# A change to a kernel

A Trainium2 kernel in Tile for eight cores. Each change is traced through the code before it is run; then its result is given, and at the end why.

## The inputs

From the reference program:

~~~python
kernel_name = 'mk_adaln_d1_jaxref_r4_0fc955'
~~~

The reference program's inputs, by name, type and shape, before any split over the cores:

~~~text
L0_attn_x: bfloat16 [2, 2048, 256]
L0_attn_ln_w: bfloat16 [256]
L0_attn_ln_b: bfloat16 [256]
L0_attn_f_W_in: bfloat16 [1024, 256]
L0_attn_f_W_conv: bfloat16 [512, 4]
L0_attn_f_b_conv: bfloat16 [512]
L0_attn_f_W_x: bfloat16 [48, 512]
L0_attn_f_W_dt: bfloat16 [512, 16]
L0_attn_f_b_dt: bfloat16 [512]
L0_attn_f_A_log: bfloat16 [512, 16]
L0_attn_f_D: bfloat16 [512]
L0_attn_f_W_out: bfloat16 [256, 512]
L0_attn_b_W_in: bfloat16 [1024, 256]
L0_attn_b_W_conv: bfloat16 [512, 4]
L0_attn_b_b_conv: bfloat16 [512]
L0_attn_b_W_x: bfloat16 [48, 512]
L0_attn_b_W_dt: bfloat16 [512, 16]
L0_attn_b_b_dt: bfloat16 [512]
L0_attn_b_A_log: bfloat16 [512, 16]
L0_attn_b_D: bfloat16 [512]
L0_attn_b_W_out: bfloat16 [256, 512]
L0_ffn_gate_w: bfloat16 [8, 256]
L0_ffn_w1: bfloat16 [8, 256, 256]
L0_ffn_b1: bfloat16 [8, 256]
L0_ffn_w2: bfloat16 [8, 256, 256]
L0_ffn_b2: bfloat16 [8, 256]
L0_ffn_w3: bfloat16 [8, 256, 256]
L0_ffn_b3: bfloat16 [8, 256]
L0_ffn_sw1: bfloat16 [512, 256]
L0_ffn_sw2: bfloat16 [512, 256]
L0_ffn_sw3: bfloat16 [256, 512]
L0_c: bfloat16 [2, 256]
L0_wmod: bfloat16 [256, 1536]
~~~

## The kernel

This version passes the check below.

~~~python
import contextlib
import numpy as np
import concourse.bass as bass
import concourse.tile as tile
from concourse import mybir
F32 = mybir.dt.float32
BF16 = mybir.dt.bfloat16
AF = mybir.ActivationFunctionType
ALU = mybir.AluOpType
T, D, DI, NS, R = 2048, 256, 512, 8, 16
CH = 512
NCH = T // CH
EPS = 1e-5
def input_shard_spec():
    return {}
def _core_tables():
    eye = np.eye(128, dtype=np.float32)
    rev = eye[::-1].copy()
    tab = np.zeros((8, 128, 3 * 128 + 4), np.float32)
    for pid in range(8):
        dr, nh = (pid // 2) % 2, pid % 2
        tab[pid, :, 0:128] = rev if dr else eye
        tab[pid, :, 128:256] = eye * (1 - dr)
        tab[pid, :, 256:384] = eye * dr
        tab[pid, :, 384] = 1 - dr
        tab[pid, :, 385] = dr
        tab[pid, :, 386] = 1 - nh
    return tab
def kernel(tc, ins, outs):
    nc = tc.nc
    out = outs[0]
    xf = ins["L0_attn_x"][:, :, :].rearrange("b t d -> (b t) d")
    P = lambda d, n: ins["L0_attn_%s_%s" % (d, n)]
    G = lambda n: ins["L0_ffn_" + n]
    pid = nc.sync.partition_id()
    b_own = pid // 4
    dr = (pid // 2) % 2
    nh = pid % 2
    pid_v = nc.scalar.partition_id()
    dr_v = (pid_v // 2) % 2
    tab = nc.inline_tensor(_core_tables(), name="core_tab")
    eye_rev = np.concatenate([np.eye(128, dtype=np.float32), np.eye(128, dtype=np.float32)[::-1]], axis=1)
    cst = nc.inline_tensor(np.ascontiguousarray(eye_rev), name="eye_rev")
    ET = mybir.EngineType
    with contextlib.ExitStack() as es:
        cp = es.enter_context(tc.tile_pool(name="const", bufs=1))
        wk = es.enter_context(tc.tile_pool(name="work", bufs=2, reuse_waits="tile"))
        dp = es.enter_context(tc.tile_pool(name="dram", bufs=2, space=bass.MemoryType.DRAM))
        pm = es.enter_context(tc.tile_pool(name="pm", bufs=4, space=bass.MemoryType.PSUM))
        pb = es.enter_context(tc.tile_pool(name="pb", bufs=3, space=bass.MemoryType.PSUM))
        py = es.enter_context(tc.tile_pool(name="py", bufs=1, space=bass.MemoryType.PSUM))
        es.enter_context(tc.manual_schedule(engines={ET.PE, ET.Activation, ET.DVE, ET.Pool, ET.SP}))
        pro = tc.tile_pool(name="pro", bufs=1)
        pp = pro.__enter__()
        wide = [False]
        cnt = [0]
        def mm():
            if wide[0]:
                cnt[0] += 1
                if cnt[0] % 2:
                    return pb.tile([128, 512], F32, name="pd", tag="pd")
            return pm.tile([128, 512], F32, name="mm", tag="mm")
        xts = {}
        def load_x(c):
            xt = xts[c] = wk.tile([128, 4, 256], BF16, name="xt")
            for j in range(4):
                i = c * 4 + j
                off = b_own * T + i * 128 + dr * (1920 - 256 * i)
                nc.sync.dma_start(out=xt[:, j, :], in_=xf[bass.ds(off, 128), :])
        load_x(0)
        cT = pp.tile([128, 2, 3], BF16, name="cT")
        c_in = ins["L0_c"]
        for k in range(2):
            nc.scalar.dma_start(out=cT[:, k, 0:2], in_=c_in[:, k * 128:(k + 1) * 128].rearrange("b p -> p b"))
            nc.sync.dma_start(out=cT[:, k, 2:3], in_=c_in[bass.ds(b_own, 1), k * 128:(k + 1) * 128].rearrange("b p -> p b"))
        sel_f = pp.tile([128, 388], F32, name="sel_f")
        nc.sync.dma_start(out=sel_f[:], in_=tab[bass.ds(pid, 1), :, :].rearrange("o p f -> (o p) f"))
        wmod = pp.tile([128, 2, 1536], BF16, name="wmod")
        wm_in = ins["L0_wmod"][:, :].rearrange("(k p) f -> p k f", p=128)
        nc.scalar.dma_start(out=wmod[:, :, 0:512], in_=wm_in[:, :, 0:512])
        NV = 4 + 1 + 1 + 1 + NS
        vv, win, wxp, wdt, wou = {}, {}, {}, {}, {}
        r = lambda ap: ap.rearrange("(k p) f -> p k f", p=128)
        r1 = lambda ap: ap.rearrange("(k p o) -> p k o", p=128, o=1)
        for d in "fb":
            vv[d] = pp.tile([128, 4, NV], BF16, name="vec_" + d)
            win[d] = pp.tile([128, 8, 256], BF16, name="win_" + d)
            nc.scalar.dma_start(out=vv[d][:, :, 0:4], in_=r(P(d, "W_conv")[:, :]))
            nc.sync.dma_start(out=win[d][:, 0:4, :], in_=P(d, "W_in")[0:512, :].rearrange("(k p) f -> p k f", p=128))
        lnw = pp.tile([128, 2, 2], BF16, name="lnw")
        for i, n in enumerate(("ln_w", "ln_b")):
            nc.gpsimd.dma_start(out=lnw[:, :, i:i + 1], in_=ins["L0_attn_" + n][:].rearrange("(k p o) -> p k o", p=128, o=1))
        for d in "fb":
            t = vv[d]
            nc.gpsimd.dma_start(out=t[:, :, 4:5], in_=r1(P(d, "b_conv")[:]))
            wxp[d] = pp.tile([32, 512], BF16, name="wxp_" + d)
            nc.sync.dma_start(out=wxp[d][0:16, :], in_=P(d, "W_x")[0:16, :])
            nc.sync.dma_start(out=wxp[d][16:24, :], in_=P(d, "W_x")[bass.ds(nh * NS + 32, NS), :])
            nc.sync.dma_start(out=wxp[d][24:32, :], in_=P(d, "W_x")[bass.ds(nh * NS + 16, NS), :])
        for d in "fb":
            t = vv[d]
            wdt[d] = pp.tile([128, 4, 16], BF16, name="wdt_" + d)
            nc.gpsimd.dma_start(out=wdt[d][:], in_=P(d, "W_dt")[:, :].rearrange("(k p) f -> p k f", p=128))
            nc.sync.dma_start(out=t[:, :, 5:6], in_=r1(P(d, "b_dt")[:]))
            nc.sync.dma_start(out=t[:, :, 6:7], in_=r1(P(d, "D")[:]))
            nc.sync.dma_start(out=t[:, :, 7:7 + NS], in_=r(P(d, "A_log")[:, bass.ds(nh * NS, NS)]))
            wou[d] = pp.tile([128, 2, 512], BF16, name="wou_" + d)
        nc.sync.dma_start(out=wmod[:, :, 512:1536], in_=wm_in[:, :, 512:1536])
        for d in "fb":
            nc.sync.dma_start(out=win[d][:, 4:8, :], in_=P(d, "W_in")[512:1024, :].rearrange("(k p) f -> p k f", p=128))
        load_x(1)
        for d in "fb":
            nc.sync.dma_start(out=wou[d][:], in_=P(d, "W_out")[:, :].rearrange("(k p) f -> p k f", p=128))
        sel = pp.tile([128, 384], BF16, name="sel")
        perm_t = cp.tile([128, 128], BF16, name="perm")
        perm, S0, S1 = perm_t[:], sel[:, 128:256], sel[:, 256:384]
        m0, m1, h0 = sel_f[:, 384:385], sel_f[:, 385:386], sel_f[:, 386:387]
        er = cp.tile([128, 256], BF16, name="er")
        eye, rev = er[:, 0:128], er[:, 128:256]
        mhalf = cp.tile([128, 4], F32, name="mhalf")
        ones = ones_k = cp.tile([128, 512], BF16, name="ones")
        nc.vector.memset(ones[:], 1.0)
        warm = py.tile([128, 512], F32, name="warm", tag="yp")
        def warm_pe(n):
            for _ in range(n):
                nc.tensor.matmul(warm[:], ones[:, 0:128], ones[:], start=True, stop=True)
        warm_pe(12)
        nc.gpsimd.memset(mhalf[:], -0.5)
        nc.gpsimd.affine_select(eye, ones[:, 0:128], pattern=[[1, 128]], compare_op=ALU.is_equal, fill=0.0, base=0, channel_multiplier=-1)
        nc.gpsimd.affine_select(rev, ones[:, 0:128], pattern=[[1, 128]], compare_op=ALU.is_equal, fill=0.0, base=-127, channel_multiplier=1)
        cS = cp.tile([128, 2, 3], BF16, name="cS")
        nc.scalar.activation(cS[:], cT[:], AF.Silu)
        ps = mm()
        for k in range(2):
            nc.tensor.matmul(ps[:], cS[:, k, 2:3].to_broadcast([128, 128]), wmod[:, k, 0:512], start=(k == 0), stop=(k == 1))
        sa_o = cp.tile([128, 256], F32, name="sa_o")
        ca_o = cp.tile([128, 256], F32, name="ca_o")
        nc.scalar.activation(ca_o[:], ps[:, 256:512], AF.Identity, bias=1.0)
        nc.scalar.copy(sa_o[:], ps[:, 0:256])
        def ln_stats(src, n, tagp):
            st = wk.tile([128, n, 6], F32, name="st", tag="st" + tagp)
            mv = wk.tile([128, n, 2], F32, name="mv", tag="mv" + tagp)
            for j in range(n):
                nc.vector.bn_stats(st[:, j, :], src[:, j, :])
                nc.vector.bn_aggr(mv[:, j, :], st[:, j, :])
            ve = wk.tile([128, n], F32, name="ve", tag="ve" + tagp)
            rs = wk.tile([128, n], F32, name="rs", tag="rs" + tagp)
            nc.gpsimd.tensor_scalar(ve[:], mv[:, :, 1], EPS, None, op0=ALU.add)
            nc.gpsimd.tensor_tensor(rs[:], ve[:], mhalf[:, 0:n], op=ALU.pow)
            return mv, rs
        def ln_norm(dst, src, mv, rs, n, act=False):
            if act:
                nb = wk.tile([128, n], F32, name="nb")
                nc.gpsimd.tensor_tensor(nb[:], mv[:, :, 0], rs[:], op=ALU.mult)
                nc.gpsimd.tensor_scalar(nb[:], nb[:], -1.0, None, op0=ALU.mult)
                yield
                yield
                for j in range(n):
                    nc.scalar.activation(dst[:, j, :], src[:, j, :], AF.Identity, scale=rs[:, j:j + 1], bias=nb[:, j:j + 1])
                return
            for j in range(n):
                nc.vector.tensor_scalar(dst[:, j, :], src[:, j, :], mv[:, j, 0:1], rs[:, j:j + 1], op0=ALU.subtract, op1=ALU.mult)
        def bc4(t, n):
            return t[:].unsqueeze(1).to_broadcast([128, n, 256])
        vec = cp.tile([128, 4, NV], F32, name="vec")
        negA = cp.tile([128, 4, NS], F32, name="negA")
        dD = cp.tile([128, 4, 128], BF16, name="dD")
        lnwf = cp.tile([128, 2, 2], F32, name="lnwf")
        wxT = cp.tile([128, 2, 4, 512], BF16, name="wxT")
        wzT = cp.tile([128, 2, 512], BF16, name="wzT")
        wpT = cp.tile([128, 4, 136], BF16, name="wpT")
        wdT = cp.tile([128, 512], BF16, name="wdT")
        woT = cp.tile([128, 4, 256], BF16, name="woT")
        car = cp.tile([128, 4, NS], F32, name="car")
        snd = [cp.tile([128, 8, 256], BF16, name="snd%d" % i) for i in range(2)]
        def prep_conv():
            nc.vector.tensor_scalar(vec[:, :, 0:4], vv["f"][:, :, 0:4], m0, None, op0=ALU.mult)
            nc.vector.scalar_tensor_tensor(vec[:, :, 0:4], vv["b"][:, :, 0:4], m1, vec[:, :, 0:4], op0=ALU.mult, op1=ALU.add)
            nc.vector.tensor_copy(lnwf[:], lnw[:])
            dg = {}
            for j in range(4):
                for d in "fb":
                    t = pp.tile([128, 4, 128], BF16, name="dg_%s%d" % (d, j))
                    for k in range(4):
                        if j < 2:
                            nc.vector.tensor_scalar(t[:, k, :], S0 if d == "f" else S1, vec[:, k, j:j + 1], None, op0=ALU.mult)
                        else:
                            nc.scalar.mul(t[:, k, :], S0 if d == "f" else S1, vec[:, k, j:j + 1])
                    dg[d, j] = t
            def go():
                for j in range(4):
                    for i in range(2):
                        ps = mm()
                        for k in range(4):
                            for s, d in enumerate("fb"):
                                nc.tensor.matmul(ps[:, k * 128:(k + 1) * 128], win[d][:, k, i * 128:(i + 1) * 128], dg[d, j][:, k, :], start=(s == 0), stop=(s == 1))
                        if i:
                            nc.vector.tensor_copy(wxT[:, i, j, :], ps[:])
                        else:
                            nc.scalar.copy(wxT[:, i, j, :], ps[:])
            return go
        def prep_rest():
            nc.vector.tensor_scalar(vec[:, :, 4:NV], vv["f"][:, :, 4:NV], m0, None, op0=ALU.mult)
            nc.vector.scalar_tensor_tensor(vec[:, :, 4:NV], vv["b"][:, :, 4:NV], m1, vec[:, :, 4:NV], op0=ALU.mult, op1=ALU.add)
            ps = mm()
            for k in range(4):
                for s, d in enumerate("fb"):
                    nc.tensor.matmul(ps[:, k * 32:(k + 1) * 32], wxp[d][:, k * 128:(k + 1) * 128], (S0, S1)[s][0:32, 0:32], start=(s == 0), stop=(s == 1))
            nc.gpsimd.memset(wpT[:], 0.0)
            nc.vector.tensor_copy(wpT[:, :, 0:24], ps[:, 0:128].rearrange("p (k f) -> p k f", k=4)[:, :, 0:24])
            nc.vector.tensor_copy(wpT[:, :, 128:136], ps[:, 0:128].rearrange("p (k f) -> p k f", k=4)[:, :, 24:32])
            ps = mm()
            for k in range(4):
                for s, d in enumerate("fb"):
                    nc.tensor.matmul(ps[0:16, k * 128:(k + 1) * 128], wdt[d][:, k, :], (S0, S1)[s], start=(s == 0), stop=(s == 1))
            nc.gpsimd.memset(wdT[:], 0.0)
            nc.vector.tensor_copy(wdT[0:16, :], ps[0:16, :])
        def prep_z():
            for i in range(2):
                ps = mm()
                for k in range(4):
                    for s, d in enumerate("fb"):
                        nc.tensor.matmul(ps[:, k * 128:(k + 1) * 128], win[d][:, 4 + k, i * 128:(i + 1) * 128], (S0, S1)[s], start=(s == 0), stop=(s == 1))
                nc.scalar.copy(wzT[:, i, :], ps[:])
                yield
        def prep_out():
            Dh = cp.tile([128, 4, 1], F32, name="Dh")
            nc.gpsimd.tensor_scalar(Dh[:], vec[:, :, 6:7], h0, None, op0=ALU.mult)
            for k in range(4):
                nc.gpsimd.tensor_scalar(dD[:, k, :], eye, Dh[:, k, :], None, op0=ALU.mult)
        def prep_wo():
            for k in range(4):
                ps = mm()
                for i in range(2):
                    for s, d in enumerate("fb"):
                        nc.tensor.matmul(ps[:, i * 128:(i + 1) * 128], wou[d][:, i, k * 128:(k + 1) * 128], (S0, S1)[s], start=(s == 0), stop=(s == 1))
                nc.scalar.copy(woT[:, k, :], ps[:, 0:256])
                yield
        xnTs, fr = {}, {}
        def lnpart(c):
            xt = xts[c]
            hn = wk.tile([128, 4, 256], BF16, name="hn", bufs=1)
            h_ = wk.tile([128, 4, 256], BF16, name="h_", bufs=1)
            xnT = xnTs[c] = wk.tile([128, 2, 3 + CH], BF16, name="xnT", bufs=3)
            if c == 0:
                nc.gpsimd.memset(xnT[:, :, 0:3], 0.0)
            else:
                nc.gpsimd.tensor_copy(xnT[:, :, 0:3], xnTs[c - 1][:, :, CH:CH + 3])
            mv, rs = ln_stats(xt, 4, "a")
            yield
            yield "D"
            if c > 0:
                yield
            if c == 0:
                for j in range(4):
                    hf = wk.tile([128, 2, 256], F32, name="hf", bufs=1)[:, 0, :]
                    nc.vector.scalar_tensor_tensor(hf, xt[:, j, :], mv[:, j, 0:1], ca_o[:], op0=ALU.subtract, op1=ALU.mult)
                    nc.vector.scalar_tensor_tensor(h_[:, j, :], hf, rs[:, j:j + 1], sa_o[:], op0=ALU.mult, op1=ALU.add)
            else:
                yield from ln_norm(hn, xt, mv, rs, 4, act=True)
                yield
                for j in range(0, 4, 2):
                    hf = wk.tile([128, 2, 256], F32, name="hf", bufs=1)
                    nc.gpsimd.tensor_tensor(hf[:], hn[:, j:j + 2, :], bc4(ca_o, 2), op=ALU.mult)
                    yield
                    nc.gpsimd.tensor_tensor(h_[:, j:j + 2, :], hf[:], bc4(sa_o, 2), op=ALU.add)
                    yield
                yield
                yield
            mv, rs = ln_stats(h_, 4, "b")
            yield
            yield
            yield from ln_norm(hn, h_, mv, rs, 4, act=c > 0)
            yield
            for k in range(2):
                ps = mm()
                for j in range(4):
                    nc.tensor.matmul(ps[:, j * 128:(j + 1) * 128], hn[:, j, k * 128:(k + 1) * 128], perm, start=True, stop=True)
                nc.scalar.activation(xnT[:, k, 3:3 + CH], ps[:], AF.Identity, scale=lnwf[:, k, 0:1], bias=lnwf[:, k, 1:2])
                yield
        def front(c):
            f = fr[c] = {}
            xnT = xnTs[c]
            xc = f["xc"] = wk.tile([128, 4, CH], BF16, name="xc")
            sz = f["sz"] = wk.tile([128, 4, CH], BF16, name="sz")
            dt = f["dt"] = wk.tile([128, 4, CH], BF16, name="dt")
            dtu = wk.tile([128, 4, CH], BF16, name="dtu", bufs=1)
            uT = f["uT"] = wk.tile([128, 4, 512], BF16, name="uT")
            Cb = f["Cb"] = wk.tile([128, 8, CH], BF16, name="Cb")
            dbc = wk.tile([128, CH], BF16, name="dbc", bufs=1)
            BT = wk.tile([128, 32], BF16, name="BT")
            bcd = dp.tile([8, CH], BF16, name="bcd")
            dB = f["dB"] = []
            pxc = {}
            def conv(k, q):
                if q == 0:
                    pxc[k] = mm()
                for i in range(2):
                    nc.tensor.matmul(pxc[k][:], wxT[:, i, q, k * 128:(k + 1) * 128], xnT[:, i, q:q + CH], start=(q == 0 and i == 0), stop=(q == 3 and i == 1))
            def silu_x(k):
                nc.scalar.activation(xc[:, k, :], pxc.pop(k)[:], AF.Silu, bias=vec[:, k, 4:5])
            def zmm(k):
                ps = pxc[4 + k] = mm()
                for i in range(2):
                    nc.tensor.matmul(ps[:], wzT[:, i, k * 128:(k + 1) * 128], xnT[:, i, 3:3 + CH], start=(i == 0), stop=(i == 1))
            def silu_z(k):
                ps = pxc.pop(4 + k)
                nc.scalar.activation(sz[:, k, :], ps[:], AF.Silu)
            def xproj():
                ps = pxc["x"] = mm()
                for k in range(4):
                    nc.tensor.matmul(ps[:], wpT[:, k, 0:128], xc[:, k, :], start=(k == 0), stop=(k == 3))
            def xevac():
                nc.vector.tensor_copy(dbc[:], pxc.pop("x")[:])
                nc.sync.dma_start(out=bcd[:], in_=dbc[16:24, :])
                for g in range(2):
                    nc.sync.dma_start(out=Cb[:, g * 4:g * 4 + 4, :], in_=bcd[g * 4:g * 4 + 4, :].unsqueeze(0).to_broadcast([128, 4, CH]))
            def bproj():
                ps = pxc["b"] = mm()
                for j in range(4):
                    for k in range(4):
                        nc.tensor.matmul(ps[:, j * 8:(j + 1) * 8], xc[:, k, j * 128:(j + 1) * 128], wpT[:, k, 128:136], start=(k == 0), stop=(k == 3))
            def bevac():
                nc.vector.tensor_copy(BT[:], pxc.pop("b")[:, 0:32])
            def diag(j):
                t = wk.tile([128, NS, 128], BF16, name="diag", bufs=8)
                nc.gpsimd.affine_select(t[:], BT[:, j * 8:(j + 1) * 8].unsqueeze(2).to_broadcast([128, NS, 128]), pattern=[[0, NS], [1, 128]], compare_op=ALU.is_equal, fill=0.0, base=0, channel_multiplier=-1)
                dB.append(t)
            def dtproj(k):
                ps = mm()
                nc.tensor.matmul(ps[:], wdT[:, k * 128:(k + 1) * 128], dbc[:], start=True, stop=True)
                nc.scalar.activation(dt[:, k, :], ps[:], AF.Softplus, bias=vec[:, k, 5:6])
            def u(k, eng):
                eng.tensor_tensor(dtu[:, k, :], dt[:, k, :], xc[:, k, :], op=ALU.mult)
            def uTk(k):
                ps = mm()
                for j in range(4):
                    nc.tensor.matmul(ps[:, j * 128:(j + 1) * 128], dtu[:, k, j * 128:(j + 1) * 128], eye, start=True, stop=True)
                nc.scalar.copy(uT[:, :, k * 128:(k + 1) * 128], ps[:].rearrange("p (j f) -> p j f", j=4))
            if c == 0:
                for k in range(4):
                    for q in range(4):
                        conv(k, q)
                    silu_x(k)
                xproj()
                bproj()
                xevac()
                bevac()
                for j in range(4):
                    diag(j)
                for k in range(4):
                    dtproj(k)
                u(0, nc.vector)
                uTk(0)
                f["dt_ok"], f["uT_ok"] = True, 3
                yield "go"
                for k in range(1, 4):
                    u(k, nc.vector)
                    uTk(k)
                    yield
                yield "hold"
                for k in range(0, 4, 2):
                    zmm(k)
                    zmm(k + 1)
                    yield
                    silu_z(k)
                    silu_z(k + 1)
                yield "free"
                return
            for k in range(3):
                for q in range(4):
                    conv(k, q)
                    yield
            yield "hold"
            for k in range(3):
                silu_x(k)
            conv(3, 0)
            conv(3, 1)
            yield
            conv(3, 2)
            conv(3, 3)
            zmm(0)
            yield
            silu_x(3)
            silu_z(0)
            zmm(1)
            zmm(2)
            yield
            silu_z(1)
            silu_z(2)
            zmm(3)
            xproj()
            yield
            silu_z(3)
            bproj()
            xevac()
            yield
            bevac()
            for k in range(4):
                dtproj(k)
            f["dt_ok"] = True
            yield "free"
            for k in range(4):
                u(k, nc.gpsimd)
                yield
                diag(k)
                if k > 0:
                    uTk(k - 1)
                yield
            f["uT_ok"] = 2
            yield
            uTk(3)
            f["uT_ok"] = 3
            yield
        def run(g):
            for _ in g:
                pass
        modf = cp.tile([128, 2, 2, 256], F32, name="modf")
        modb = cp.tile([128, 4, 2, 256], BF16, name="modb")
        modr = {}
        for b in range(2):
            for i, n in enumerate(("ca", "cb")):
                modr[n, b] = modf[:, i, b, :]
            for i, n in enumerate(("sa", "ga", "sb", "gb")):
                modr[n, b] = modb[:, i, b, :]
        def mods():
            mrow = pp.tile([2, 6, 256], F32, name="mrow")
            mrb = pp.tile([2, 6, 256], BF16, name="mrb")
            for f in range(3):
                ps = mm()
                for k in range(2):
                    nc.tensor.matmul(ps[0:2, :], cS[:, k, 0:2], wmod[:, k, f * 512:(f + 1) * 512], start=(k == 0), stop=(k == 1))
                for i in range(2):
                    m = 2 * f + i
                    nc.scalar.activation(mrow[:, m, :], ps[0:2, i * 256:(i + 1) * 256], AF.Identity, bias=1.0 if m in (1, 4) else 0.0)
                yield
            g_ = mrow[:, 2:6:3, :]
            t1 = pp.tile([2, 2, 256], F32, name="t1")
            t2 = pp.tile([2, 2, 256], F32, name="t2")
            nc.vector.tensor_scalar(t1[:], g_, 0.0, 2.0, op0=ALU.is_ge, op1=ALU.mult)
            nc.vector.tensor_scalar(t1[:], t1[:], 1.0, None, op0=ALU.subtract)
            nc.vector.tensor_tensor(t2[:], g_, t1[:], op=ALU.mult)
            nc.vector.scalar_tensor_tensor(g_, t2[:], 0.25, t1[:], op0=ALU.max, op1=ALU.mult)
            yield
            nc.scalar.copy(mrb[:], mrow[:])
            mdf = dp.tile([2, 6, 256], F32, name="mdf")
            mdb = dp.tile([2, 6, 256], BF16, name="mdb")
            nc.sync.dma_start(out=mdf[:], in_=mrow[:])
            nc.sync.dma_start(out=mdb[:], in_=mrb[:])
            for i, m in enumerate((1, 4)):
                nc.sync.dma_start(out=modf[:, i, :, :], in_=mdf[:, m, :].unsqueeze(0).to_broadcast([128, 2, 256]))
            for i, m in enumerate((0, 2, 3, 5)):
                nc.sync.dma_start(out=modb[:, i, :, :], in_=mdb[:, m, :].unsqueeze(0).to_broadcast([128, 2, 256]))
            yield
        g0 = lnpart(0)
        while next(g0) != "D":
            pass
        nc.vector.tensor_copy(sel[:], sel_f[:, 0:384])
        nc.vector.tensor_copy(perm, sel_f[:, 0:128])
        pc = prep_conv()
        next(g0)
        pc()
        run(g0)
        prep_rest()
        g0 = front(0)
        l1 = lnpart(1)
        next(l1)
        next(l1)
        next(l1)
        for v in g0:
            if v == "go":
                break
        nc.scalar.activation(negA[:], vec[:, :, 7:7 + NS], AF.Exp)
        nc.vector.tensor_scalar(negA[:], negA[:], -1.0, None, op0=ALU.mult)
        prep_out()
        ffw, K = {}, {}
        def ffn_loads(fp):
            for n in ("w1", "w3", "w2"):
                ffw[n] = fp.tile([128, 2, 2048], BF16, name=n + "T")
                nc.sync.dma_start_transpose(out=ffw[n][:], in_=G(n)[:, :, :].rearrange("e r c -> (e r) c"))
            for n in ("sw1", "sw2"):
                ffw[n] = fp.tile([128, 2, 512], BF16, name=n + "T")
                nc.sync.dma_start_transpose(out=ffw[n][:], in_=G(n)[:, :])
            ffw["sw3"] = fp.tile([128, 4, 256], BF16, name="sw3T")
            nc.sync.dma_start_transpose(out=ffw["sw3"][:], in_=G("sw3")[:, :])
            K["b3d"] = fp.tile([128, 8, 256], BF16, name="b3d")
            nc.gpsimd.memset(K["b3d"][:], 0.0)
            K["e"] = fp.tile([128, 2, 8], F32, name="ebase")
            nc.gpsimd.memset(K["e"][:], float(np.e))
            K["msk"] = fp.tile([128, 2, 128], BF16, name="msk")
            nc.gpsimd.memset(K["msk"][:], 0.0)
            K["wgt"] = fp.tile([128, 2, 128], BF16, name="wgt")
            nc.gpsimd.memset(K["wgt"][:], 0.0)
            for e in range(8):
                nc.sync.dma_start(out=K["b3d"][e:e + 1, e, :], in_=G("b3")[e:e + 1, :])
            for rd in range(2):
                xd = K["xd", rd] = fp.tile([128, 2, 256], BF16, name="xd%d" % rd)
                for b in range(2):
                    if rd == 0:
                        off = b * T + 512 + pid * 128
                    else:
                        off = b * T + pid * 128 + b_own * 1024
                    nc.sync.dma_start(out=xd[:, b, :], in_=xf[bass.ds(off, 128), :])
        def ffn_prep(fp):
            bn = wk.tile([128, 4, 256], BF16, name="bn", tag="h_", bufs=1)
            for i, n in enumerate(("b1", "b2", "gate_w")):
                nc.sync.dma_start(out=bn[0:8, i, :], in_=G(n)[:, :])
            for _ in range(4):
                yield
            ps = mm()
            for i in range(3):
                for k in range(2):
                    nc.tensor.matmul(ps[:, (2 * i + k) * 8:(2 * i + k + 1) * 8], bn[0:8, i, k * 128:(k + 1) * 128], eye[0:8, 0:8], start=True, stop=True)
            K["b12"] = fp.tile([128, 4, 8], F32, name="b12")
            K["gwT"] = fp.tile([128, 2, 8], BF16, name="gwT")
            nc.scalar.copy(K["b12"][:], ps[:, 0:32].rearrange("p (k e) -> p k e", k=4))
            nc.scalar.copy(K["gwT"][:], ps[:, 32:48].rearrange("p (k e) -> p k e", k=2))
            yield
            for rd in range(2):
                xd = K["xd", rd]
                h1 = K["h1", rd] = fp.tile([128, 2, 256], F32, name="h1_%d" % rd)
                mv, rs = ln_stats(xd, 2, "f")
                yield
                yield
                yield
                yield from ln_norm(h1, xd, mv, rs, 2)
                yield
                for b in range(2):
                    nc.gpsimd.tensor_tensor(h1[:, b, :], h1[:, b, :], modr["ca", b], op=ALU.mult)
                    nc.gpsimd.tensor_tensor(h1[:, b, :], h1[:, b, :], modr["sa", b], op=ALU.add)
                    yield
        ALLC = [list(range(8))]
        def a2a(fp, rd):
            rcv = fp.tile([128, 8, 256], BF16, name="rcv", tag="rcv")
            with tc.collective(replica_groups=ALLC, shared_outs=[rcv[:]], sems=1) as cc:
                (rs_,) = cc.sems
                inc = cc.remote_dma_broadcast_einops(rcv[:], snd[rd][:], remote_sem=rs_, rearrange="R p S c -> S p R c")
                cc.wait_inc(rs_, inc, acquire=[rcv[:]])
            return rcv
        def ffn(fp, rd, rcv):
            xd, h1 = K["xd", rd], K["h1", rd]
            x1 = wk.tile([128, 2, 256], F32, name="x1", tag="hf", bufs=1)
            h2 = fp.tile([128, 2, 256], BF16, name="h2")
            for b in range(2):
                ps = mm()
                for i in range(4):
                    nc.tensor.matmul(ps[:, 0:256], rev if i >= 2 else eye, rcv[:, 4 * b + i, :], start=(i == 0), stop=(i == 3))
                nc.vector.scalar_tensor_tensor(h1[:, b, :], ps[:, 0:256], 0.5, h1[:, b, :], op0=ALU.mult, op1=ALU.add)
                nc.vector.tensor_tensor(h1[:, b, :], h1[:, b, :], modr["ga", b], op=ALU.mult)
                nc.vector.tensor_tensor(x1[:, b, :], xd[:, b, :], h1[:, b, :], op=ALU.add)
                yield
            mv, rs = ln_stats(x1, 2, "f")
            yield
            yield
            yield from ln_norm(h1, x1, mv, rs, 2)
            for b in range(2):
                nc.vector.tensor_tensor(h1[:, b, :], h1[:, b, :], modr["cb", b], op=ALU.mult)
                nc.vector.tensor_tensor(h2[:, b, :], h1[:, b, :], modr["sb", b], op=ALU.add)
            yield
            h2T = fp.tile([128, 2, 256], BF16, name="h2T")
            ps = mm()
            for k in range(2):
                for b in range(2):
                    nc.tensor.matmul(ps[:, k * 256 + b * 128:k * 256 + (b + 1) * 128], h2[:, b, k * 128:(k + 1) * 128], eye, start=True, stop=True)
            nc.scalar.copy(h2T[:], ps[:].rearrange("p (k t) -> p k t", k=2))
            yield
            gz = wk.tile([128, 4, 256], BF16, name="gz", tag="hn", bufs=1)
            xpb = wk.tile([128, 4, 512], BF16, name="xpb", tag="uT")
            spend = []
            def shared_mm(k):
                ps = mm()
                for h, n in enumerate(("sw1", "sw2")):
                    for i in range(2):
                        nc.tensor.matmul(ps[:, h * 256:(h + 1) * 256], ffw[n][:, i, k * 128:(k + 1) * 128], h2T[:, i, :], start=(i == 0), stop=(i == 1))
                spend.append((k, ps))
            def shared_act():
                for k, ps in spend:
                    s1 = fp.tile([128, 256], BF16, name="s1", bufs=2)
                    nc.scalar.activation(s1[:], ps[:, 0:256], AF.Silu)
                    nc.vector.tensor_tensor(gz[:, k, :], ps[:, 256:512], s1[:], op=ALU.mult)
                spend.clear()
            lg = fp.tile([128, 2, 8], F32, name="lg")
            ps = mm()
            for b in range(2):
                for k in range(2):
                    nc.tensor.matmul(ps[:, b * 8:(b + 1) * 8], h2T[:, k, b * 128:(b + 1) * 128], K["gwT"][:, k, :], start=(k == 0), stop=(k == 1))
            nc.vector.tensor_copy(lg[:], ps[:, 0:16].rearrange("p (g e) -> p g e", g=2))
            yield
            mx = fp.tile([128, 2, 8], F32, name="mx")
            ex = fp.tile([128, 2, 8], F32, name="ex")
            msk = K["msk"]
            wgt = K["wgt"]
            sm = fp.tile([128, 2], F32, name="sm")
            if rd:
                for k in range(2):
                    shared_mm(k)
                hot = mm()
                for _ in range(10):
                    nc.tensor.matmul(hot[:], eye, ones_k[:], start=True, stop=True)
            for b in range(2):
                nc.vector.max(mx[:, b, :], lg[:, b, :])
            for b in range(2):
                nc.vector.tensor_scalar(ex[:, b, :], lg[:, b, :], mx[:, b, 0:1], None, op0=ALU.subtract)
                nc.vector.tensor_scalar(msk[:, b, 0:8], lg[:, b, :], mx[:, b, 1:2], None, op0=ALU.is_ge)
            nc.gpsimd.tensor_tensor(ex[:], K["e"][:], ex[:], op=ALU.pow)
            yield
            yield
            nc.vector.tensor_reduce(sm[:], ex[:], axis=mybir.AxisListType.X, op=ALU.add)
            nc.vector.reciprocal(sm[:], sm[:])
            for b in range(2):
                nc.vector.scalar_tensor_tensor(wgt[:, b, 0:8], ex[:, b, :], sm[:, b:b + 1], msk[:, b, 0:8], op0=ALU.mult, op1=ALU.mult)
            mskT = fp.tile([128, 256], BF16, name="mskT")
            ps = mm()
            for b in range(2):
                nc.tensor.matmul(ps[:, b * 128:(b + 1) * 128], msk[:, b, :], eye, start=True, stop=True)
            nc.vector.tensor_copy(mskT[:], ps[:, 0:256])
            xsb = [wk.tile([128, 4, 512], BF16, name="xsb", tag="xc") for _ in range(1 + rd)]
            hsb = wk.tile([128, 4, 512], BF16, name="hsb", tag="sz")
            v4 = lambda t, i: t[:, i % 4, :].rearrange("p (m t) -> p m t", m=2)
            xsl = lambda e: v4(xsb[e // 4 if rd else 0], e)
            if not rd:
                wrow = dp.tile([8, 256], BF16, name="wrow")
                wT = fp.tile([8, 256], BF16, name="wT")
                ps = mm()
                for b in range(2):
                    nc.tensor.matmul(ps[:, b * 128:(b + 1) * 128], wgt[:, b, :], eye, start=True, stop=True)
                nc.vector.tensor_copy(wT[:], ps[0:8, 0:256])
                nc.sync.dma_start(out=wrow[:], in_=wT[:])
                wbc = wk.tile([128, 8, 256], BF16, name="wbc", tag="dt")
                nc.sync.dma_start(out=wbc[:], in_=wrow[:].unsqueeze(0).to_broadcast([128, 8, 256]))
            def scale(e):
                if rd:
                    wb = mm()
                    for b in range(2):
                        nc.tensor.matmul(wb[:, b * 128:(b + 1) * 128], wgt[:, b, e:e + 1].to_broadcast([128, 128]), eye, start=True, stop=True)
                    nc.vector.tensor_tensor(xsl(e), wb[:, 0:256].unsqueeze(1).to_broadcast([128, 2, 256]), h2T[:], op=ALU.mult)
                else:
                    nc.gpsimd.tensor_tensor(xsl(e), wbc[:, e, :].unsqueeze(1).to_broadcast([128, 2, 256]), h2T[:], op=ALU.mult)
            def up(e):
                xs, hs = xsl(e), v4(hsb, e)
                ps = mm()
                for m in range(2):
                    for i in range(2):
                        nc.tensor.matmul(ps[:, m * 256:(m + 1) * 256], ffw["w1"][:, i, e * 256 + m * 128:e * 256 + (m + 1) * 128], xs[:, i, :], start=(i == 0), stop=(i == 1))
                    nc.scalar.activation(hs[:, m, :], ps[:, m * 256:(m + 1) * 256], AF.Silu, bias=K["b12"][:, m, e:e + 1])
            def down(e):
                xs, hs = xsl(e), v4(hsb, e)
                p2 = mm()
                x2 = v4(xpb, e % 2)
                for m in range(2):
                    o2 = p2[:, m * 256:(m + 1) * 256]
                    for i in range(2):
                        nc.tensor.matmul(o2, ffw["w2"][:, i, e * 256 + m * 128:e * 256 + (m + 1) * 128], hs[:, i, :], start=(i == 0), stop=(i == 1))
                    nc.scalar.activation(x2[:, m, :], o2, AF.Identity, bias=K["b12"][:, 2 + m, e:e + 1])
                p3 = mm()
                for m in range(2):
                    o3 = p3[:, m * 256:(m + 1) * 256]
                    nc.tensor.matmul(o3, K["b3d"][:, e, m * 128:(m + 1) * 128], mskT[:], start=True, stop=False)
                    for i in range(2):
                        nc.tensor.matmul(o3, ffw["w3"][:, i, e * 256 + m * 128:e * 256 + (m + 1) * 128], xs[:, i, :], start=False, stop=(i == 1))
                pr = xpb[:, 2 + e % 2, :]
                if rd:
                    nc.vector.tensor_tensor(pr, p3[:], xpb[:, e % 2, :], op=ALU.mult)
                else:
                    x3 = wk.tile([128, CH], BF16, name="x3", tag="dbc", bufs=1)
                    nc.scalar.copy(x3[:], p3[:])
                    nc.gpsimd.tensor_tensor(pr, x3[:], xpb[:, e % 2, :], op=ALU.mult)
                return pr
            def acc(e, pr):
                nc.tensor.matmul(yacc[:], eye, pr, start=(e == 0), stop=False)
            yacc = (py if rd else pm).tile([128, 512], F32, name="yacc", tag="yp" if rd else "mm")
            last = []
            def step(e):
                pr = down(e)
                if last:
                    acc(*last.pop())
                last.append((e, pr))
            if rd:
                yield "experts"
                shared_act()
                for k in range(2, 4):
                    shared_mm(k)
                for e in range(3):
                    scale(e)
                shared_act()
                up(0)
                for e in range(8):
                    if e + 3 < 8:
                        scale(e + 3)
                    if e + 1 < 8:
                        up(e + 1)
                    step(e)
            else:
                for _ in range(3):
                    yield
                for e in range(4):
                    scale(e)
                    yield
                yield "hold"
                shared_mm(0)
                shared_mm(1)
                yield
                shared_act()
                shared_mm(2)
                shared_mm(3)
                yield
                shared_act()
                for e in range(4):
                    up(e)
                    if e == 1:
                        yield
                yield "free"
                for e in range(4):
                    step(e)
                    scale(e + 4)
                    yield
                yield "hold"
                for e in range(4, 8):
                    up(e)
                    if e == 5:
                        yield
                yield "free"
                for e in range(4, 8):
                    step(e)
                    yield
            last = last[0]
            for m in range(2):
                for k in range(4):
                    nc.tensor.matmul(yacc[:, m * 256:(m + 1) * 256], ffw["sw3"][:, k, m * 128:(m + 1) * 128], gz[:, k, :], start=False, stop=False)
            e, pr = last
            nc.tensor.matmul(yacc[:], eye, pr, start=False, stop=True)
            yo = wk.tile([128, 4, 256], BF16, name="yo", tag="h_", bufs=1)
            yT = yo[:, 0:2, :].rearrange("p a b -> p (a b)")
            ot = yo[:, 2:4, :]
            nc.scalar.copy(yT, yacc[:])
            yield
            for b in range(2):
                ps = mm()
                for m in range(2):
                    nc.tensor.matmul(ps[:, m * 128:(m + 1) * 128], yT[:, m * 256 + b * 128:m * 256 + (b + 1) * 128], eye, start=True, stop=True)
                nc.vector.tensor_tensor(h1[:, b, :], ps[:, 0:256], modr["gb", b], op=ALU.mult)
                nc.vector.tensor_tensor(ot[:, b, :], h1[:, b, :], x1[:, b, :], op=ALU.add)
            yield
            every = dp.tile([8, 128, 512], BF16, name="every")
            ev = every[:]
            with tc.collective(replica_groups=ALLC, shared_outs=[ev], sems=1) as cc:
                (rs_,) = cc.sems
                inc = cc.remote_dma_broadcast_einops(ev, ot.rearrange("p g c -> p (g c)"), remote_sem=rs_, repeat="R p c -> S R p c")
                cc.wait_inc(rs_, inc, acquire=[ev])
            for b in range(2):
                o = lambda a, n: out[b, a:a + n, :].rearrange("(s p) c -> s p c", p=128)
                ee = every[:, :, b * 256:(b + 1) * 256]
                q = nc.sync if rd == 0 else (nc.sync, nc.scalar)[b]
                if rd == 0:
                    q.dma_start(out=o(512, 512), in_=ee[0:4])
                    q.dma_start(out=o(1024, 512), in_=ee[4:8])
                else:
                    q.dma_start(out=o(0, 512), in_=ee[0:4])
                    q.dma_start(out=o(1536, 512), in_=ee[4:8])
        def out_proj(c, yg):
            for j in range(4):
                i = c * 4 + j
                ps = mm()
                for k in range(4):
                    nc.tensor.matmul(ps[:, 0:256], yg[:, k, j * 128:(j + 1) * 128], woT[:, k, :], start=(k == 0), stop=(k == 3))
                rd = 0 if 4 <= i < 12 else 1
                s = (i - 4) if rd == 0 else (i if i < 4 else i - 8)
                slot = s + dr_v * (7 - 2 * s)
                nc.scalar.copy(snd[rd][:, bass.ds(slot, 1), :], ps[:, 0:256].unsqueeze(1))
                if j % 2:
                    yield
        fpx = {}
        def background(c):
            if c == 0:
                load_x(2)
                yield from l1
                yield from front(1)
            elif c < NCH - 1:
                yield from front(c + 1)
            else:
                for _ in range(9):
                    yield
                rcv = a2a(fpx["p"], 0)
                for _ in range(4):
                    yield
                yield "two"
                yield from ffn(fpx["p"], 0, rcv)
        def side(c):
            if c == 0:
                yield from prep_z()
                yield from g0
                yield from mods()
                yield from prep_wo()
                pro.__exit__(None, None, None)
                fpx["p"] = es.enter_context(tc.tile_pool(name="ffn", bufs=1, reuse_waits="tile"))
                ffn_loads(fpx["p"])
                yield from lnpart(2)
                return
            for _ in range(7):
                yield
            yield from out_proj(c - 1, ygs[c - 1])
            if c == 1:
                load_x(3)
                for _ in range(3):
                    yield
                yield from lnpart(3)
            if c == 2:
                yield from ffn_prep(fpx["p"])
        NU = NCH * 32
        LE, LD = 8, 2
        pds, dAs, hhs, yps, ygs = {}, {}, {}, {}, {}
        todo = []
        def unit(u):
            return u // 32, (u // 8) % 4, u % 8
        def emit_exp(u):
            c, k, n = unit(u)
            dA = dAs[u] = wk.tile([128, CH], F32, name="dA", bufs=LE + 1)
            nc.scalar.activation(dA[:], fr[c]["dt"][:, k, :], AF.Exp, scale=negA[:, k, n:n + 1])
        def emit_dB(u):
            c, k, n = unit(u)
            pd = pds[u] = pb.tile([128, CH], F32, name="pd", tag="pd")
            for j in range(4):
                nc.tensor.matmul(pd[:, j * 128:(j + 1) * 128], fr[c]["uT"][:, j, k * 128:(k + 1) * 128], fr[c]["dB"][j][:, n, :], start=True, stop=True)
        def emit_scan(u):
            c, k, n = unit(u)
            if n % 2 == 0:
                hhs[u // 2] = wk.tile([128, 2, CH], BF16, name="hh", bufs=4)
            hh = hhs[u // 2]
            init = 0.0 if c == 0 else car[:, k, n:n + 1]
            nc.vector.tensor_tensor_scan(hh[:, n % 2, :], dAs.pop(u)[:], pds.pop(u)[:], initial=init, op0=ALU.mult, op1=ALU.add)
            if n % 2:
                on_dve = c < NCH - 1 and k % 2 == 1 and n == 7
                hc = wk.tile([128, 2, CH], BF16, name="hc", bufs=3)
                (nc.vector if on_dve else nc.gpsimd).tensor_tensor(hc[:], hh[:], fr[c]["Cb"][:, n - 1:n + 1, :], op=ALU.mult)
                if c < NCH - 1:
                    nc.scalar.copy(car[:, k, n - 1:n + 1], hh[:, :, CH - 1])
                todo.append((u + 5, "acc", u, hc))
        def emit_due(u):
            while todo and todo[0][0] <= u:
                _, kind, v, t = todo.pop(0)
                c, k, n = unit(v)
                if kind == "acc":
                    if n == 1:
                        yps[c, k] = py.tile([128, CH], F32, name="yp", tag="yp")
                        nc.tensor.matmul(yps[c, k][:], dD[:, k, :], fr[c]["xc"][:, k, :], start=True, stop=False)
                    for q in range(2):
                        nc.tensor.matmul(yps[c, k][:], eye, t[:, q, :], start=False, stop=(n == 7 and q == 1))
                    if n == 7:
                        todo.insert(0, (u + 1, "gate", v, None))
                else:
                    if k == 0:
                        ygs[c] = wk.tile([128, 4, CH], BF16, name="yg", bufs=1)
                    nc.vector.tensor_tensor(ygs[c][:, k, :], yps[c, k][:], fr[c]["sz"][:, k, :], op=ALU.mult)
        nexp = [0]
        hold = [False]
        bgs = [None]
        two = [False]
        def advance(g):
            v = next(g, None)
            if v == "hold":
                hold[0] = True
            elif v == "free":
                hold[0] = False
            elif v == "two":
                two[0] = True
        def ready(c, key, v):
            return fr.get(c, {}).get(key, -1) >= v
        def need(c, key, v):
            while not ready(c, key, v):
                advance(bgs[0])
        def exps(u):
            n = 0
            while nexp[0] < NU and (nexp[0] <= u or (not hold[0] and n < 2 and nexp[0] <= u + LE and ready(nexp[0] // 32, "dt_ok", 1))):
                need(nexp[0] // 32, "dt_ok", 1)
                emit_exp(nexp[0])
                nexp[0] += 1
                n += 1
        for u in range(3):
            emit_exp(u)
            nexp[0] += 1
        for u in range(LD):
            emit_dB(u)
        bg = sd = iter(())
        for u in range(NU):
            c = u // 32
            if u % 32 == 0:
                run(bg)
                run(sd)
                hold[0] = False
                bg, sd = background(c), side(c)
                bgs[0] = bg
            exps(u + 1)
            if u + LD < NU:
                need((u + LD) // 32, "uT_ok", unit(u + LD)[1])
                emit_dB(u + LD)
            emit_scan(u)
            emit_due(u)
            advance(bg)
            if two[0] and u % 2:
                advance(bg)
            advance(sd)
        u = NU
        while todo:
            emit_due(u)
            u += 1
        wide[0] = True
        def tail():
            yield from out_proj(NCH - 1, ygs[NCH - 1])
            rcv = a2a(fpx["p"], 1)
            for _ in range(8):
                yield
            yield from ffn(fpx["p"], 1, rcv)
        tl = tail()
        live = True
        while live:
            v = next(tl, None)
            if v == "experts":
                break
            live = next(bg, "end") != "end"
        run(bg)
        run(tl)
~~~

## The check

Each version is built for the chip and then run in the instruction-level simulator with its race detector on. The run must end, and the outputs must be finite and agree with the reference within bounds. A version can fail by a data race, a semaphore race, a deadlock, NaN or inf, wrong values, a read of memory that it has not written, or a refusal by the build. The simulator fills memory that was never written with NaN and refuses most reads of bytes that still belong to an earlier tile. Tile gives a tile its slot at its first write; tiles of one tag take their slots in the order in which the code first writes them, while other ready work may be reordered; a deadlock over slots is found when the kernel is built.

## Change 1, to the kernel above

~~~diff
--- before.py
+++ after.py
@@ -464,9 +464,8 @@
         prep_rest()
         g0 = front(0)
         l1 = lnpart(1)
-        next(l1)
-        next(l1)
-        next(l1)
+        for _ in range(10):
+            next(l1)
         for v in g0:
             if v == "go":
                 break
@@ -642,6 +641,7 @@
                 for m in range(2):
                     for i in range(2):
                         nc.tensor.matmul(ps[:, m * 256:(m + 1) * 256], ffw["w1"][:, i, e * 256 + m * 128:e * 256 + (m + 1) * 128], xs[:, i, :], start=(i == 0), stop=(i == 1))
+                for m in range(2):
                     nc.scalar.activation(hs[:, m, :], ps[:, m * 256:(m + 1) * 256], AF.Silu, bias=K["b12"][:, m, e:e + 1])
             def down(e):
                 xs, hs = xsl(e), v4(hsb, e)
@@ -651,7 +651,8 @@
                     o2 = p2[:, m * 256:(m + 1) * 256]
                     for i in range(2):
                         nc.tensor.matmul(o2, ffw["w2"][:, i, e * 256 + m * 128:e * 256 + (m + 1) * 128], hs[:, i, :], start=(i == 0), stop=(i == 1))
-                    nc.scalar.activation(x2[:, m, :], o2, AF.Identity, bias=K["b12"][:, 2 + m, e:e + 1])
+                for m in range(2):
+                    nc.scalar.activation(x2[:, m, :], p2[:, m * 256:(m + 1) * 256], AF.Identity, bias=K["b12"][:, 2 + m, e:e + 1])
                 p3 = mm()
                 for m in range(2):
                     o3 = p3[:, m * 256:(m + 1) * 256]
@@ -829,7 +830,7 @@
             init = 0.0 if c == 0 else car[:, k, n:n + 1]
             nc.vector.tensor_tensor_scan(hh[:, n % 2, :], dAs.pop(u)[:], pds.pop(u)[:], initial=init, op0=ALU.mult, op1=ALU.add)
             if n % 2:
-                on_dve = c < NCH - 1 and k % 2 == 1 and n == 7
+                on_dve = (c < NCH - 1 and k % 2 == 1 and n == 7) or u >= NU - 4
                 hc = wk.tile([128, 2, CH], BF16, name="hc", bufs=3)
                 (nc.vector if on_dve else nc.gpsimd).tensor_tensor(hc[:], hh[:], fr[c]["Cb"][:, n - 1:n + 1, :], op=ALU.mult)
                 if c < NCH - 1:
@@ -895,6 +896,8 @@
                 emit_dB(u + LD)
             emit_scan(u)
             emit_due(u)
+            if u >= NU - 6:
+                continue
             advance(bg)
             if two[0] and u % 2:
                 advance(bg)
~~~

### Trace

1. Hunks in order.
 - `l1` gets ten `next` calls before `front(0)` runs: tags `hn`, `h_`, `hf`, `nb`, `xnT`, stats tags.
 - `up`: both halves of `ps` are multiplied before either `Silu` read; one `mm` bank, tag `sz`.
 - `down`: the same for `p2` and `x2`; one bank, tag `uT`.
 - `on_dve` is also true for u >= 124: the `hc` product moves engine.
 - `if u >= NU - 6: continue` skips `advance(bg)`, the second `advance(bg)` and `advance(sd)` for u = 122..127.

2. Prologue hunk. Yields of `lnpart(1)`: 1 after the stats, 2 is "D", 3 for `c > 0`, 4 and 5 inside `ln_norm`, 6 after it, then 7 to 10 around the `hf` products and sums. So ten calls end with all of `h_` written. Are the operands there? `load_x(1)`, `ca_o`, `sa_o` and `mhalf` are emitted earlier, and `run(g0)` has emitted every `hn`, `h_`, `hf` read of chunk 0. No `mm` tile is taken in these ten. This closes.

3. Does an earlier `front(1)` break something? `l1` has yields 11 to 19 left, so u=0 reaches 11, u=8 reaches 19, and `front(1)` starts at u=9 instead of u=16. `wzT` comes from `prep_z` at u=0 and 1; the first `zmm` of `front(1)` is at u=23. `front(0)` in the side generator runs u=2..8, so its last `dtu` use (u=4) precedes the write by `u(0, nc.gpsimd)` at u=28. `lnpart(2)` starts at u=18, after `xnTs[1]` is complete.

4. PSUM in the same window: `pxc[0]`, `pxc[1]`, `pxc[2]` are taken at u=9, 13, 17 and held until `silu_x` at u=22. `mods` at u=9..11 and `prep_wo` at u=14..17 hold one `mm` tile at a time and evacuate it within their own step. Three held plus one is four, and slots come from a free pool. The pair `zmm(k)`, `zmm(k + 1)` at u=6 and 7 meets only the single `ps` of `lnpart(1)`. It fits.

5. `up` and `down`. The second half's `start=True` clears bits over the bank, as the Trainium skill's PSUM page says, but not data. Half 0 has finished its group by then and no accumulation follows, so both halves hold their sums when ACT reads. The `bias` indices `m` and `2 + m` are unchanged. Harmless.

6. `on_dve`. Odd u from 124 up are 125 and 127 (c=3, k=3, n=5 and 7). Operands are bf16 SBUF tiles starting at partition 0: legal on VectorE. `hc` has 3 slots: at u=125, 121 and 123 are live, since acc(119) was emitted at u=124; at u=127, acc(121) was emitted at 126. No later instruction is needed to free a slot.

7. The `continue`. The side generator for c=3 has 7 yields and two from `out_proj`, so it ended near u=105; nothing is lost there. `bg` must be counted. `background(3)`: nine yields at u=96..104; `a2a` and four yields at u=105..108; "two" at u=109. Since 109 is odd, the second advance in the same unit enters `ffn(…, 0, …)`. Call its yields F1, F2, and so on.

8. F list for rd=0: F1, F2 after each half of `x1`; F3, F4 around stats; F5 `h2`; F6 `h2T`; F7 `lg`; F8, F9 after `pow`; F10..F12 the three bare yields; F13..F16 `scale`; F17 "hold"; F18, F19 the shared part; F20 at `e == 1`; F21 "free"; F22..F25 steps 0..3; F26 "hold"; F27; F28 "free"; F29..F32 steps 4..7; F33 after `nc.scalar.copy(yT, yacc[:])`; F34 after the output sum.

9. Even units give one advance, odd ones two. u=109 reaches F1, 110 F2, 111 F4, 113 F7, 115 F10, 117 F13, 119 F16, 121 F19. Before the change, u=127 reached F28. Now the loop ends at F19. `hold[0]` stays true from F17, but `exps` still emits every index `nexp[0] <= u`, so the scans are fed.

10. Does the tail tolerate the nine missing advances? Each trip does `next(tl)`, then `next(bg, "end")`. T1 and T2 are `out_proj`; T3 emits `a2a` and the first of eight yields; T10 is the eighth; T11 enters `ffn(…, 1, …)`. Trip k leaves `bg` at F(19+k), so when T11 is emitted `bg` stands at F29. Formerly `bg` ran F29..F34 and ended on trip 7, well before.

11. T11 emits `x1 = wk.tile([128, 2, 256], F32, name="x1", tag="hf", bufs=1)` and its first write, `nc.vector.tensor_tensor(x1[:, b, :], xd[:, b, :], h1[:, b, :], op=ALU.add)`. The one `hf` slot belongs to round 0's `x1`. Its last read is `nc.vector.tensor_tensor(ot[:, b, :], h1[:, b, :], x1[:, b, :], op=ALU.add)`, in the segment that ends at F34, emitted on trip 15.

12. Can anything order that read first? `tc.manual_schedule(engines={ET.PE, ET.Activation, ET.DVE, ET.Pool, ET.SP})` names DVE, and both instructions are on `nc.vector`. The write needs the release, and the release needs a read that stands behind it on the same queue; the Trainium skill's PSUM page calls the VectorE queue strict FIFO. The write waits for an instruction it blocks. Even a count wrong by a yield or two does not help: F34 was needed by T11 and F29 is reached, five short.

13. Further places of the same kind: `h2T` (`bufs=1`) of round 1 is copied at T16, after F34, so it would be free by then; `mskT` follows later still. Only `x1` collides.

14. Weighing: the prologue, PSUM regrouping and `hc` hunks hold up. The skipped advances leave round 0 of `ffn` unfinished when round 1 asks for its single `hf` slot, a cycle on every schedule that keeps the DVE order. The forecast is a slot deadlock, which should be found while the kernel is built.

Verdict before the run: it deadlocks (chance of passing: 4 in 100).

### Result

The version deadlocked.

~~~text
concourse.bass_interp.DeadlockException: Deadlock detected!
Tile x1_3184 (needed by I-3193, InstTensorTensor from kernel.py::549) is waiting for a slot of tag 'hf' of pool 'work' (bufs=1); all of that tag's slots are held by x1_2713.
If the tiles on a line above must be live at the same time, raise bufs= for their tag or give some of them another tag.
Core 0, ins I-3217, InstTensorScalarPtr from kernel.py::547 deadlocked waiting for instruction I-3193, InstTensorTensor from kernel.py::549 to start in instruction I-3217
Core 0, ins I-3218, InstTensorTensor from kernel.py::548 deadlocked waiting for instruction I-3217, InstTensorScalarPtr from kernel.py::547 to complete in instruction I-3218
Core 0, ins I-3219, InstTensorTensor from kernel.py::549 deadlocked waiting for instruction I-3218, InstTensorTensor from kernel.py::548 to complete in instruction I-3219
Core 0, ins I-3240, InstBNStats from kernel.py::144 deadlocked waiting for instruction I-3193, InstTensorTensor from kernel.py::549 to complete in instruction I-3240
Core 0, ins I-3240, InstBNStats from kernel.py::144 deadlocked waiting for instruction I-3219, InstTensorTensor from kernel.py::549 to start in instruction I-3240
Core 0, ins I-3241, InstBNStatsAggregate from kernel.py::145 deadlocked waiting for instruction I-3240, InstBNStats from kernel.py::144 to complete in instruction I-3241
Core 0, ins I-3242, InstBNStats from kernel.py::144 deadlocked waiting for instruction I-3241, InstBNStatsAggregate from kernel.py::145 to start in instruction I-3242
Core 0, ins I-3243, InstBNStatsAggregate from kernel.py::145 deadlocked waiting for instruction I-3242, InstBNStats from kernel.py::144 to complete in instruction I-3243
Core 0, ins I-3246, InstTensorScalarPtr from kernels/ti
~~~

## Trying a fix

Step 11 found it: x1_3184, needed by I-3193 at line 549, is round 1's `x1`; x1_2713 is round 0's, holding the one `hf` slot. The `continue` set it off. A repair must emit round 0's remainder before round 1's `ffn`, whatever the yield count.

~~~diff
--- before.py
+++ after.py
@@ -913,4 +913,5 @@
             for _ in range(8):
                 yield
+            run(bg)
             yield from ffn(fpx["p"], 1, rcv)
         tl = tail()
~~~

`run(bg)` in `tail` emits F30 to F34 and the end of round 0 before round 1 writes `x1`, so the `hf` release stands ahead on the VectorE queue. The exhausted `bg` then ends the loop, and `run(tl)` finishes. The new risk is PSUM: round 0 from F20 on now meets `wide[0]` and `out_proj`. Two shared tiles are live beside one `pm` tile, later `yacc` beside `p2` and `p3`; both fit four slots. The other hunks could still hide a fault. Chance of passing: 88 in 100.

The patched version passed the check.

The run confirms that with `run(bg)` in `tail` the slot cycle is gone and the whole version agrees with the reference; it was not run on a chip. The patch cures the fault. It gives up interleaving F30 to F34 with round 1's first steps; the passing kernel, too, emitted all of round 0 before round 1's `ffn`. The try's "must" is too strict: a tag of its own for round 1's `x1` would remove this slot wait without that order. No run tested the other hunks alone.

## Why change 1 failed

Both `x1` tiles use `tag="hf", bufs=1`. `manual_schedule` lists `ET.DVE`, so code order holds on VectorE: where the first write of a tile and the last read of the tile whose slot it takes are both on VectorE, the read must come first. The passing kernel had the same tag, but its `bg` ended on trip 7, which ended the tail loop, and only `run(tl)` after the loop entered round 1. The `continue` leaves `bg` nine yields further back, so trip 11 enters round 1 with `bg` at F29, before the read in the segment that ends at F34.

On a chip. The build stops while the instructions are being ordered, so no program exists and nothing reaches a chip.

The trace in hindsight. The cause was reached correctly. Steps 9 to 12 decided it, and their counts hold when recounted. The message confirms step 11's pair and step 12's fixed VectorE order, and settles that the build finds the cycle. The patched version keeps the `continue` and all the other hunks, so its pass agrees with the closings of steps 2 to 7 for the version as a whole, though it tests no hunk alone. It enters round 1 only after round 0 has ended, so step 13's claim that `h2T` and `mskT` would not collide is not run and rests on the code.

To carry over. When a change skips or delays advances of one generator under a manual schedule, recount where it stands when a second generator first writes a tile of a tag they share and no slot of that tag is free. A slot must become free without any instruction that stands behind that write, on the same engine or through a chain of queues and waits.
